# A change to a kernel

A Trainium2 kernel in raw Bass. Each change is traced through the code before it is run; then its result is given, and at the end why.

## The inputs

From the reference program:

~~~python
kernel_name = 'mk_prb_d2_jaxref_r4_2d0a06'
~~~

The reference program's inputs, by name, type and shape:

~~~text
L0_attn_seq_embeddings: float32 [8, 1024, 256]
L0_attn_in_proj_w: float32 [1024, 256]
L0_attn_conv_w: float32 [512, 1, 4]
L0_attn_conv_b: float32 [512]
L0_attn_x_proj_w: float32 [96, 512]
L0_attn_dt_proj_w: float32 [512, 64]
L0_attn_dt_proj_b: float32 [512]
L0_attn_A_log: float32 [512, 16]
L0_attn_D: float32 [512]
L0_attn_out_proj_w: float32 [256, 512]
L0_attn_ffn_w1: float32 [1024, 256]
L0_attn_ffn_b1: float32 [1024]
L0_attn_ffn_w2: float32 [256, 1024]
L0_attn_ffn_b2: float32 [256]
L0_ffn_scores: float32 [1024, 8]
L0_ffn_expert_weights: float32 [1024, 2]
L0_ffn_top_experts: int32 [1024, 2]
L0_ffn_w1: float32 [256, 2048]
L0_ffn_w2: float32 [2048, 256]
L1_attn_qkv_w: float32 [256, 768]
L1_attn_qkv_b: float32 [768]
L1_attn_w1_write: float32 [256, 64]
L1_attn_w2_write: float32 [256, 64]
L1_attn_w1_read: float32 [256, 64]
L1_attn_w2_read: float32 [256, 64]
L1_attn_memv_w: float32 [256, 256]
L1_attn_memv_b: float32 [256]
L1_attn_memg_w: float32 [256, 16]
L1_attn_memg_b: float32 [16]
L1_attn_mem_scale: float32 [16]
L1_attn_out_w: float32 [256, 256]
L1_attn_out_b: float32 [256]
L1_attn_J: float32 [6, 6]
L1_attn_decays: float32 [16]
L1_ffn_W1: float32 [1024, 256]
L1_ffn_b1: float32 [1024]
L1_ffn_W2: float32 [256, 1024]
L1_ffn_b2: float32 [256]
L1_ffn_scale: float32 []
~~~

## The kernel

This version passes the check below. Parts that the changes do not touch are left out, as marked.

~~~python
from contextlib import ExitStack
import concourse.bass as bass
from concourse import mybir
F32 = mybir.dt.float32
F32R = mybir.dt.float32r
BF16 = mybir.dt.bfloat16
ALU = mybir.AluOpType
ACT = mybir.ActivationFunctionType
AX_X = mybir.AxisListType.X
P = 128
B, S, D = 8, 1024, 256
NT = S // P
KD = D // P
HALF = 512
NC = S // HALF
TC = HALF // P
DI, NS, DTR, NCONV = 512, 16, 64, 4
# ... lines 18 to 21 left out
H, DH, NG = 16, 16, 8
# ... lines 23 to 28 left out
FCH = 3
# ... lines 30 to 32 left out
FR = 7 * H
# ... lines 34 to 50 left out
def ring_plan(units, orders=None):
    plan, owner, turn = {}, {}, {"a": {}, "v": {}}
# ... lines 53 to 61 left out
    for n, (name, banks, drainers) in enumerate(units):
        need = {"a": 0, "v": 0}
        for bank in banks:
# ... lines 65 to 67 left out
        for bank in banks:
            owner[bank] = mine
        assert name not in plan
        plan[name] = (banks, n + 1, need, mine)
# ... lines 72 to 79 left out
MD = MI // ND
# ... lines 81 to 149 left out
        for unit in side_units(i):
# ... lines 151 to 167 left out
    tasks, before = {}, {}
    def add(engine, unit, length, tick, *after, late=None):
        kind = (engine, unit[0])
        tasks[(engine,) + unit] = (length, tick, [a for a in after + (before.get(kind),) if a],
                                    LATE[engine] if late is None else late)
        before[kind] = (engine,) + unit
# ... lines 174 to 248 left out
    for unit, start, _ in side_times():
        kind, j, last = unit[0], unit[1], unit[-1]
        after = {
            "xt": lambda: [("a", "norm", j, TC * unit[2] + TC - 1), ("p", "res", NC * (j - 1) + unit[2], TC - 1),
                           ("p", "xm", NC * (j - 1) + unit[2], MI - 1),
                           only(j == 1, ("p", "mh", MOE_PASSES - NC + unit[2], MF - 1))],
            "xm": lambda: [("a", "xt", j // NC, j % NC, KD - 1), ("p", "cv", j - 1, MI - 1), ("p", "m", j - 3, KD - 1)],
            "cv": lambda: [("a", "xm", j, last)],
# ... lines 257 to 315 left out
    for name, (length, tick, after, late) in tasks.items():
# ... lines 317 to 332 left out
def places(unit, width_of):
    out, at = [], 0
    for one in unit:
        out.append((one, at, width_of(*one)))
        at += width_of(*one)
    return out, at
def exps_plan():
    plan, at, out = {}, 0, []
    for g in range(PAIRS):
        for n, unit in enumerate(EXP_UNITS):
# ... lines 343 to 346 left out
            last = max(len(OUT_UNITS) * g + k + 1 for k, (tiles, ch) in enumerate(OUT_UNITS)
# ... lines 348 to 353 left out
def exps_of(g, jt, ch):
    for n, unit in enumerate(EXP_UNITS):
        for one, off, width in places(unit, exp_width)[0]:
            if one == (jt, ch):
                at, both, _ = EXPS_AT[g, n]
                return at, both // 2, off, width
def last_exp(g):
    return ("st", g, len(EXP_UNITS) - 1)
WIDE_BANKS = ([4, 5], [6, 7], [0, 1])
# ... lines 363 to 369 stand in the diff
           "wo": 0.61, "mt": 0.25, "ot": 0.96}
LEAD = 18
LAG = 3
SPANS = {"early": (-40, -27), "late": (-25, 5), "second": (-4, 31), "mlp": (21, 75), "close": (4, 30)}
def scores_length(unit, width_of):
    return sum(max(0.12, width_of(*one) / 2230) for one in unit)
# ... lines 376 to 378 left out
def layer1_tasks():
    tasks, before, place = {}, {}, {}
    def add(engine, unit, length, tick, *after, late=None):
        kind = (engine, unit[0])
        tasks[(engine,) + unit] = (length, tick, [a for a in after + (before.get(kind),) if a],
                                    LATE[engine] if late is None else late)
        before[kind] = (engine,) + unit
    def spread(units, first, span):
        total, at = sum(LENGTH[u[0]] for u in units), 0.0
        for u in units:
            place[u] = first + span[0] + (span[1] - span[0]) * at / total
            at += LENGTH[u[0]]
    def dense(unit, *after, a=(), v=()):
        kind = unit[0]
        add("p", unit, LENGTH[kind], place[unit], *after)
        if kind in EMPTY_A:
            add("a", unit, EMPTY_A[kind], place[unit], ("p",) + unit, *a)
        if kind in EMPTY_V:
            add("v", unit, EMPTY_V[kind], place[unit], (("a" if kind in ("xt", "qk", "pa", "pb") else "p"),) + unit, *v)
    def tiles(*kind):
        return [kind + (c, k) for c in range(NC) for k in range(KD)]
    def project(n):
        for u, (i, c) in enumerate([(i, c) for i in range(2) for c in range(NC)]):
            old = (n, u // 2 - 1, u % 2) if u > 1 else (n - 1, 1, u % 2)
            dense(("qk", n, i, c), ("v", "xt", n // 2, c, KD - 1), ("v", "weights_lo", 0), a=[("s", "save") + old] if n or u > 1 else [])
# ... lines 404 to 409 left out
        for n, unit in enumerate(MAX_UNITS):
# ... lines 411 to 419 left out
        for n, unit in enumerate(EXP_UNITS):
# ... lines 421 to 437 left out
    for b in range(B):
        first = b * ROW
        spread(tiles("xt", b) + [("qk", 2 * b, i, c) for i in range(2) for c in range(NC)], first, SPANS["early"])
        spread([u for c in range(NC) for u in
                [(kind, b, t) for t in range(TC * c, TC * (c + 1)) for kind in ("pa", "pb")] + [("lt", b, c), ("jw", b, c)]
                + [(kind, b, c, ch) for ch in range(FCH) for kind in ("fw", "fr")] + [("ms", b, c, i) for i in range(2)]],
               first, SPANS["late"])
        spread([("qk", 2 * b + 1, i, c) for i in range(2) for c in range(NC)], first, SPANS["second"])
        spread([(kind, b, r) for kind in ("e1", "e2") for r in range(4)]
               + [u for q in range(-1, NQ) for u in [("f1", b, q + 1, i) for i in range(MF // 2) if q + 1 < NQ]
# ... lines 448 to 450 left out
    for b in range(B):
        start = place["xt", b, 0, 0]
        add("s", ("fetch", b), 0.6, start - 20, ("p", "ms", b - 1, NC - 1, 1) if b else None, late=10.4)
# ... lines 454 to 462 left out
        for i in range(2):
            add("s", ("rows", b, i), 3.3, start - 8, ("v", "split", b), ("p", "e2", b - 1, 3) if b else None,
                late=3.0)
        for c, k in [u[2:] for u in tiles("xt", b)]:
            gone = [("p", "f1", b - 1, 2 * c + 1, MF // 2 - 1), ("p", "qk", 2 * b - 1, 1, c), ("p", "pb", b - 1, TC if c == 0 else NT - 1)]
            dense(("xt", b, c, k), ("v", "normal", b, 2 * c + 1), *(gone if b else ()))
        project(2 * b)
        project(2 * b + 1)
        for c in range(NC):
            for t in range(TC * c, TC * (c + 1)):
                n = NT * b + t
# ... lines 474 to 481 stand in the diff
            add("v", ("square", b, c), 1.86, at, ("v", "lines", b, TC * c + TC - 1),
                ("g", "feat_w", n // NC, n % NC) if n >= 0 else None)
            add("a", ("length", b, c), 2.9, at, ("v", "square", b, c))
            add("v", ("unit", b, c), 2.29, at, ("a", "length", b, c))
            dense(("lt", b, c), ("v", "unit", b, c))
            dense(("jw", b, c), ("a", "lt", b, c))
            free = ("p", "fr", b, c - 1, FCH - 1) if c else None
            add("g", ("feat_r", b, c), 4.15, at, ("v", "unit", b, c), free)
            add("g", ("feat_w", b, c), 4.14, at, ("a", "jw", b, c), free)
            for ch in range(FCH):
                dense(("fw", b, c, ch), ("g", "feat_w", b, c))
                dense(("fr", b, c, ch), ("g", "feat_r", b, c), ("p", "fw", b, c, ch),
                      v=[("v", "fw", b, c, ch), ("v", "split", b)] + ([("p", "ms", b, c - 1, 1)] if c else []))
            for ch in range(1, FCH):
                add("g", ("sum", b, c, ch), 1.22, place["fr", b, c, ch] + 1, ("v", "fr", b, c, ch))
            for i in range(2):
                dense(("ms", b, c, i), ("g", "sum", b, c, FCH - 1))
            add("a", ("logistic", b, c), 0.95, place["ms", b, c, 1], ("v", "ms", b, c, 1))
            add("v", ("gate", b, c), 2.1, place["ms", b, c, 1], ("a", "logistic", b, c), ("v", "pb", b, TC * c + TC - 1))
        for kind in ("e1", "e2"):
            for r in range(4):
                dense((kind, b, r), ("s", "rows", b, 1), ("p", "ms", b, NC - 1, 1), v=[("s", "up1" if kind == "e1" else "down1", b)])
        at = place["e1", b, 0]
        add("s", ("up1", b), 0.4, at - 12, ("p", "ms", b, NC - 1, 1), late=6.2)
        add("s", ("down1", b), 0.45, at - 12, ("p", "ms", b, NC - 1, 1), late=8.0)
# ... lines 507 to 509 left out
        add("s", ("resid", b), 0.45, at - 10, ("s", "store", b - 1, NT // 2 - 1) if b else None, late=5.4)
        add("v", ("bias", b), 2.2, at, ("s", "resid", b))
        for q in range(NQ):
            for i in range(MF // 2):
                dense(("f1", b, q, i), ("g", "below", b, i), ("p", "o", b, q - 2, TQ - 1) if q >= 2 else None)
            add("a", ("gelu", b, q), 4.5, place["f1", b, q, MF // 2 - 1] + 2, ("a", "f1", b, q, MF // 2 - 1))
            for t in range(TQ):
                dense(("o", b, q, t), ("a", "gelu", b, q), ("v", "e2", b, 3), v=[("v", "bias", b)])
        for c, k in [u[2:] for u in tiles("zt", b)]:
            dense(("zt", b, c, k), ("g", "join", NG * b + NG - 1))
        for i in range(NT // 2):
            dense(("wo", b, i), ("a", "zt", b, i // 2, KD - 1), v=[("v", "o", b, i, TQ - 1)])
            add("s", ("store", b, i), 0.5, place["wo", b, i], ("v", "wo", b, i), late=4.0)
    for g in range(PAIRS):
        pair(g)
    return tasks
# ... lines 526 to 532 stand in the diff
    if unit[1] in ("sm", "st"):
        wide = places(MAX_UNITS[unit[3]], max_width) if unit[1] == "sm" else places(EXP_UNITS[unit[3]], exp_width)
        return 1.1 * wide[1] / 2400 / length
    if unit[1] == "pv":
# ... lines 537 to 556 left out
def by_time(tasks, choices, pool_of, opens):
# ... lines 558 to 564 left out
    for name, (_, _, after, _) in tasks.items():
# ... lines 566 to 574 left out
    for _ in tasks:
# ... lines 576 to 602 left out
        length, _, _, late = tasks[name]
        end, e, unit = start + length, name[0], name[1:]
# ... lines 605 to 616 left out
        elif e in "av" and unit in banks:
# ... lines 618 to 623 left out
        for one in followers[name]:
# ... lines 625 to 632 left out
def all_tasks():
    tasks, late = layer0_tasks(), layer1_tasks()
    last, scanned = NH - 1, ("v", "gate", NH * ND - 1)
# ... lines 636 to 655 left out
    for name, (length, tick, after, wait) in late.items():
# ... lines 657 to 675 left out
    for unit in PE_ORDER:
        if unit in BANKS:
# ... lines 678 to 682 left out
def build(nc, x_in, w_in, p_in, moe1_in, moe2_in, resid, out):
    ctx = ExitStack()
    with ctx:
        def sb(name, shape, dt=F32, where=ctx):
            return where.enter_context(nc.sbuf_tensor(name, shape, dt))
        def sem(name):
            return ctx.enter_context(nc.semaphore(name))
# ... lines 690 to 694 left out
        def place(at, *buffers):
            views = []
            for name, shape, *dt in buffers:
                views.append(nc.alloc_sbuf_tensor_at(name, shape, dt[0] if dt else F32, offset=at))
                n = 4
                for extent in shape[1:]:
                    n *= extent
                at += -(-n // 32) * 32
            assert at <= arena_end, (at, arena_end)
            return views + [at]
# ... lines 705 to 707 left out
        ident = param("ident")
# ... lines 709 to 731 left out
        vals_cols = NT * H * VC1 + VP - VC1
        (qs, ks, exps, vals0, z0, parts, oT, rden, total, smax, smax2, gate_in, mem_in, gate8, l1_at) = place(
            arena_at, ("qs", [P, SLOTS, S], F32R), ("ks", [P, SLOTS, S], F32R), ("exps", [P, RING_COLS]),
            ("vals0", [P, vals_cols]), ("z0", [P, NT, D]), ("parts", [P, 2, 2, HALF], F32R), ("oT", [P, S]),
            ("rden", [P, NT, 2]), ("total", [P, NT, 2, VC1]), ("smax", [P, H, NT]), ("smax2", [P, 2, NT - TC, NC]),
            ("gate_in", [P, NT, H]), ("mem_in", [P, NT, H]), ("gate8", [P, NT]))
        l1_at = max(l1_at, early_at)
        OUT_AT = W_AT["out"][0]
        ln1_stats, ln1_mv, ln1_rstd, xn1, xT_hi, rows, later, w_hi, xT_lo, w_lo, body_at = place(
# ... lines 741 to 747 left out
            a, b = W_AT[name]
            return [part[:, a - L0_COLS:b - L0_COLS].rearrange("p (k n) -> p k n", k=k) for part in (w_hi, w_lo)]
        w_raw, _ = place(body_at - -(-4 * (OUT_AT - L0_COLS) // 32) * 32, ("w_raw", [P, OUT_AT - L0_COLS]))
# ... lines 751 to 758 stand in the diff
        g1_raw, _ = place(body_at + 4 * KD * FF, ("g1_raw", [P, KD, FF]))
        g1_hi, g1_lo, g2, h_at = place(body_at, ("g1_hi", [P, KD, FF], F32R), ("g1_lo", [P, KD, FF], F32R), ("g2", [P, MF, D]))
        h1, h1_end = place(h_at, ("h1", [P, 2, MF, QUARTER]))
# ... lines 762 to 764 left out
        xT, z, vals = (xT_hi, xT_lo), (z0, z1), (vals0, vals1)
        square, _ = place(lines_at, ("square", [P, TC, 2 * H, 6]))
# ... lines 767 to 841 left out
        setup1_v = sem("setup1_v")
# ... lines 843 to 851 left out
        drained_a = sem("drained_a")
        drained_v = sem("drained_v")
        xn_done = sem("xn_done")
        ln_var = sem("ln_var")
        ln_sqrt = sem("ln_sqrt")
        resid_in = sem("resid_in")
# ... lines 858 to 863 stand in the diff
        lines_done = sem("lines_done")
        feat_w_done = sem("feat_w_done")
        feat_r_done = sem("feat_r_done")
# ... lines 867 to 887 left out
        per_round = [chain_v, chain_a, chain_p, ring_filled, drained_a, drained_v]
        def claim(plan, unit):
            banks, _, need, _ = plan[unit]
            if need["a"]:
                nc.tensor.wait_ge(drained_a, need["a"])
# ... lines 893 to 895 left out
        def full(eng, plan, unit):
            banks, ready, _, _ = plan[unit]
            eng.wait_ge(ring_filled, ready)
            return ps[:, banks[0]:banks[-1] + 1, :].rearrange("p b n -> p (b n)")
        def drained(eng, plan, unit, who):
            eng.wait_ge(drained_a if who == "a" else drained_v, plan[unit][3][who])
# ... lines 902 to 907 left out
        def end_round(eng, leader=False):
            chain.update(v=0, a=0, p=0)
            eng.sem_inc(round_done, 1)
            if leader:
                eng.wait_ge(round_done, 5)
                for one in per_round + [round_done]:
                    eng.sem_clear(one)
# ... lines 915 to 932 left out
        def tokens(t, n=P, shift=1):
            return slice(shift + t * P, shift + t * P + n)
# ... lines 935 to 946 left out
        def _(sp):
# ... lines 948 to 966 left out
            def row_task(task):
# ... lines 968 to 987 left out
                elif kind == "again":
                    drained(sp, L0_PLAN, ("xt", min(b + 2, B - 1), NC - 1, KD - 1), "a")
# ... lines 990 to 998 left out
                elif kind == "fetch":
                    drained(sp, L0_PLAN, ("xt", b - 1, NC - 1, KD - 1), "a")
# ... lines 1001 to 1032 left out
            def attention_task(task):
# ... lines 1034 to 1070 left out
                elif kind == "save":
                    i, c = task[2:]
                    unit, half = parts[:, c, :, :], slice(c * HALF, (c + 1) * HALF)
                    for who in "av":
                        drained(sp, plan, ("qk", n, i, c), who)
                    for r, part in enumerate(((0, 0, 1), (0, 1, 0))[i]):
# ... lines 1077 to 1099 left out
                                     part.bitcast(F32)).then_inc(neg_in[n % SLOTS], 16)
                elif kind == "resid":
                    if n:
                        sp.wait_ge(out_left, 16 * (NT // 2) * n)
# ... lines 1104 to 1109 stand in the diff
                    sp.dma_start(out[n, 2 * i * P:(2 * i + 2) * P, :].rearrange("(t p) d -> p t d", p=P),
                                 x_row[:, 2 * i:2 * i + 2, :]).then_inc(out_left, 16)
            for task in SP_ORDER:
# ... lines 1113 to 1119 left out
        def _(pe):
            mm, tp = nc.tensor.matmul, nc.tensor.transpose
            def side(unit):
# ... lines 1123 to 1125 left out
                if kind == "xt":
                    c, k = unit[2], unit[3]
                    pe.wait_ge(norm_done, NT * j + TC * (c + 1))
                    for tt in range(TC):
                        last = tp(bank[:, tt * P:(tt + 1) * P], x_row0[:, TC * c + tt, k * P:(k + 1) * P], ident)
                elif kind == "xm":
                    m = unit[2]
                    drained(pe, L0_PLAN, ("xt", j // NC, j % NC, KD - 1), "a")
                    w = weight("in", KD)
                    for k in range(KD):
                        last = mm(bank, w[:, k, m * P:(m + 1) * P], xT0[:, k, half], start=(k == 0),
                                  stop=(k == KD - 1))
                elif kind == "cv":
# ... lines 1139 to 1141 left out
                    for k in range(NCONV):
                        last = mm(bank, taps[:, m, k, :], raw[:, m, k:k + HALF], start=(k == 0), stop=(k == NCONV - 1))
# ... lines 1144 to 1187 left out
                elif kind == "mh":
                    r, c = moe_part(j)
                    m = unit[2]
                    drained(pe, L0_PLAN, ("xt", 0, c, KD - 1), "a")
# ... lines 1192 to 1219 left out
            def add_y(j, e, u, d):
                slot = piece_of(j, e, u, d) % W_SLOTS
                for t in range(TC):
                    last = mm(acc_tile(t)[:, d * P:(d + 1) * P], heavy[:, slot, t * P:(t + 1) * P], ident,
                              is_transpose=True, start=(u == 0 and d == 0 and t % 2 == 0), stop=(u == NS),
                              skip_group_check=True)
# ... lines 1226 to 1251 left out
            def attend(e):
                kind, g = e[0], e[1]
                slot, use, b = g % SLOTS, g // SLOTS, g // NG
                if kind == "sm":
# ... lines 1256 to 1259 left out
                    for (it, ch), off, n in places(MAX_UNITS[e[2]], max_width)[0]:
                        for i in range(2):
                            head = slice(i * 64, i * 64 + 64)
                            last = mm(both[:, i * HALF + off:i * HALF + off + n], qs[head, slot, it * P:(it + 1) * P],
                                      ks[head, slot, ch * HALF:ch * HALF + n], start=True, stop=True,
                                      skip_group_check=True)
# ... lines 1266 to 1272 left out
                elif kind == "st":
# ... lines 1274 to 1276 left out
                    for (jt, ch), off, n in places(EXP_UNITS[e[2]], exp_width)[0]:
                        at = (ch + 1) * HALF - n
                        for i in range(2):
                            head = slice(i * 64, i * 64 + 64)
                            last = mm(both[:, i * HALF + off:i * HALF + off + n], ks[head, slot, jt * P:(jt + 1) * P],
                                      qs[head, slot, at:at + n], start=True, stop=True, skip_group_check=True)
                    last.then_inc(ring_filled, 1)
                elif kind == "pv":
# ... lines 1285 to 1293 left out
                    for place_of, jt in enumerate(crossing):
                        parity = place_of % 2
                        at, apart, off, n = exps_of(g, jt, ch)
                        for i in range(2):
                            tile = VP * (2 * parity + i)
                            first = (jt * H + 2 * (g % NG) + i) * VC1
                            last = mm(ps[tile:tile + VP, PV_BANK, HALF - n:], vals[b % 2][:, first:first + VP],
                                      exps[:, at + i * apart + off:at + i * apart + off + n], start=jt < 2,
                                      stop=jt >= TC * (ch + 1) - 2, skip_group_check=True)
                    last.then_inc(pt_read, 1)
                elif kind == "ot":
                    both = claim(plan, e)
                    pe.wait_ge(oT_done, NC * (g + 1))
                    for t in range(NT):
                        last = tp(both[:, t * P:(t + 1) * P], oT[:, t * P:(t + 1) * P], ident)
                    last.then_inc(ring_filled, 1)
            def dense(unit):
                kind, b = unit[0], unit[1]
                three = [(k, by, of) for k in range(KD) for by, of in ((0, 0), (0, 1), (1, 0))]
                if unit == ("xt", 0, 0, 0):
                    pe.wait_ge(y_gated, TC * NH * ND)
                elif unit == ("qk", 0, 0, 0):
# ... lines 1316 to 1323 stand in the diff
                    pe.wait_ge(xn_done, NT * b + TC * (c + 1))
                    for tt in range(TC):
                        last = tp(bank[:, tt * P:(tt + 1) * P], xn1[:, TC * c + tt, k * P:(k + 1) * P], ident)
                elif kind == "qk":
                    group, i, c = unit[1:]
                    b, g, w = group // 2, group % 2, weight_parts("qk")
                    drained(pe, plan, ("xt", b, c, KD - 1), "v")
                    for n, (k, by, of) in enumerate(three):
                        last = mm(bank, w[by][:, k, i * D + g * P:i * D + (g + 1) * P], xT[of][:, k, tokens(TC * c, HALF)],
                                  start=(n == 0), stop=(n == len(three) - 1))
                elif kind == "pa":
                    t, w = unit[2], weight_parts("ta")
                    drained(pe, plan, ("xt", b, t // TC, KD - 1), "v")
                    for n, (k, by, of) in enumerate(three):
                        last = mm(bank[:, 0:464], xT[of][:, k, tokens(t)], w[by][:, k, :], start=(n == 0),
                                  stop=(n == len(three) - 1))
# ... lines 1340 to 1350 stand in the diff
                    for tt in range(TC):
                        last = tp(bank[0:6 * H, tt * P:(tt + 1) * P],
                                  lines[:, c, tt, 0:H, :].rearrange("p h j -> p (h j)"), ident)
                elif kind == "jw":
                    drained(pe, plan, ("lt", b, unit[2]), "a")
                    for tt in range(TC):
                        last = mm(bank[:, tt * 96:(tt + 1) * 96], linesT[:, tt * P:(tt + 1) * P],
                                  param("jdiag")[0:96, :], start=True, stop=True)
                elif kind in ("fw", "fr"):
                    c, ch = unit[2:]
                    pe.wait_ge(feat_w_done if kind == "fw" else feat_r_done, NC * b + c + 1)
                    feat = feat_w if kind == "fw" else feat_r
                    for tt in range(TC):
                        last = tp(bank[0:FR, tt * P:(tt + 1) * P], feat[:, tt, ch * FR:(ch + 1) * FR], ident)
                elif kind == "ms":
                    c, i = unit[2:]
                    pe.wait_ge(prod_summed, (FCH - 1) * (NC * b + c + 1))
                    for j in range(2):
                        tt = 2 * i + j
                        last = mm(bank[:, j * H:(j + 1) * H], prod[:, 0, tt * P:(tt + 1) * P], param("sumpq")[0:FR, 0:H],
                                  start=True, stop=True)
                elif kind == "zt":
                    c, k = unit[2:]
                    pe.wait_ge(z_done, NG * (b + 1))
                    for tt in range(TC):
                        last = tp(bank[:, tt * P:(tt + 1) * P], z[b % 2][:, TC * c + tt, k * P:(k + 1) * P], ident)
# ... lines 1377 to 1396 left out
                elif kind == "f1":
                    q, i = unit[2:]
                    pe.wait_ge(g1_below, 4 * b + i + 1)
                    for j in range(2):
                        m = 2 * i + j
                        for n, (k, by, of) in enumerate(three):
                            last = mm(bank[:, j * QUARTER:(j + 1) * QUARTER], (g1_hi, g1_lo)[by][:, k, m * P:(m + 1) * P],
                                      xT[of][:, k, tokens(TQ * q, QUARTER)], start=(n == 0), stop=(n == len(three) - 1),
                                      skip_group_check=True)
# ... lines 1406 to 1422 left out
        def _(act):
            def f(out_, in_, func, **kw):
                return nc.scalar.activation(out_, in_, func, **kw)
# ... lines 1426 to 1432 left out
            f(neg_a[:, :], neg_a[:, :], ACT.Copy, scale=-1.0).then_inc(setup_a, 1)
# ... lines 1434 to 1438 left out
            def drain(unit):
                kind, j = unit[0], unit[1]
                bank = full(act, L0_PLAN, unit)
                if kind == "xt":
                    c, k = unit[2], unit[3]
                    f(xT0[:, k, c * HALF:(c + 1) * HALF], bank, ACT.Copy).then_inc(drained_a, 1)
                elif kind == "xm":
                    m = unit[2]
                    if m == 0 and j % NC == 0:
                        f(raw[:, :, 0:NCONV - 1], ident[:, 0:MI * (NCONV - 1)].rearrange("p (m k) -> p m k", m=MI),
                          ACT.Copy, scale=0.0).then_inc(pad_done, 1)
                    elif m == 0:
                        act.wait_ge(tail_done, j // NC + 1)
                        f(raw[:, :, 0:NCONV - 1], tail[:, :, :], ACT.Copy).then_inc(pad_done, 1)
                    f(raw[:, m, NCONV - 1:], bank, ACT.Copy).then_inc(drained_a, 1)
                    if m == MI - 1 and j % NC == 0:
# ... lines 1455 to 1457 left out
                        f(tail[:, :, :], raw[:, :, HALF:], ACT.Copy).then_inc(tail_done, 1)
                elif kind == "cv":
# ... lines 1460 to 1463 left out
                    f(xm[j % 2][:, m, :], bank, ACT.Identity, bias=param("convb")[:, m:m + 1]).then_inc(drained_a, 1)
                elif kind == "res":
                    f(gate[j % 2][:, unit[2], :], bank, ACT.Copy).then_inc(drained_a, 1)
                elif kind == "xd":
                    if j:
                        act.wait_ge(bc_saved, 16 * j)
                    f(xd_rows[:, :], bank[0:DTR + 2 * NS, :], ACT.Copy).then_inc(drained_a, 1)
                elif kind == "dl":
# ... lines 1472 to 1475 left out
                    f(delta[j % 2][:, m, :], bank, ACT.Identity, bias=param("dtb")[:, m:m + 1]).then_inc(drained_a, 1)
                elif kind == "yt":
                    act.wait_ge(tail_done, min((j + 2) // NC + 1, B))
                    f(yT[:, unit[2], :], bank, ACT.Copy).then_inc(drained_a, 1)
                elif kind == "m":
                    f(mT[:, unit[2], :], bank, ACT.Copy).then_inc(drained_a, 1)
                elif kind == "h":
                    m = unit[2]
                    f(h0[:, m, :], bank, ACT.Identity, bias=param("fb1")[:, m:m + 1]).then_inc(drained_a, 1)
                elif kind == "mh":
                    f(h0[:, unit[2], :], bank, ACT.Copy).then_inc(drained_a, 1)
            def task_of(task):
# ... lines 1488 to 1515 left out
                elif kind == "root":
# ... lines 1517 to 1519 left out
                    f(ln_minus[:, part], ln_mv[:, part, 0], ACT.Copy, scale=-1.0).then_inc(minus_done, 1)
# ... lines 1521 to 1547 left out
            def decay(k):
                j, e, n, d = k // STEPS, k // (NS * MD) % ND, k // MD % NS, k % MD
                act.wait_ge(softplus_done, deltas_done(j, e))
                if k >= banks:
# ... lines 1552 to 1556 left out
                    if old // STEPS % NC == 0 and not by_pool(old // MD % NS):
                        f(carry[:, old // (NS * MD) % ND, old // MD % NS, old % MD:old % MD + 1],
                          state_bank(old)[:, HALF - 1:HALF], ACT.Copy).then_inc(carried, 1)
                        act.wait_ge(carried, old // (NC * STEPS) * weighs_to(STEPS) + weighs_to(old % STEPS) + 1)
                f(state_bank(k), delta[j % 2][:, e * MD + d, :], ACT.Exp,
                  scale=neg_a[:, (e * MD + d) * NS + n:(e * MD + d) * NS + n + 1]).then_inc(decay_done, 1)
            plan = L1_PLAN
            def attention_task(task):
                kind, n = task[0], task[-1] if len(task) == 1 else task[1]
                if kind == "later":
                    act.wait_ge(y_gated, TC * NH * ND)
                    f(later[:, HALF - P:], param("mask"), ACT.Copy).then_inc(setup1_a, 1)
                elif kind == "st":
# ... lines 1570 to 1573 left out
                    f(exps[:, at:at + width].rearrange("p (i n) -> p i n", i=2), both, ACT.Exp,
                      scale=float(DH) ** -0.5).then_inc(drained_a, 1)
                elif kind == "mt":
# ... lines 1577 to 1579 left out
                    f(neg_hi, bank[0:2 * NT, 0:P], ACT.Copy, scale=-1.0).then_inc(drained_a, 1)
                elif kind == "turn":
# ... lines 1582 to 1585 left out
                    f(oT[:, ch * HALF:(ch + 1) * HALF], ps[:, PV_BANK, :], ACT.Copy).then_inc(oT_done, 1)
# ... lines 1587 to 1590 left out
                elif kind == "split":
                    act.wait_ge(xn_done, NT * n + 1)
                    act.wait_ge(setup1_p, 1)
                    if n:
                        act.wait_ge(rows_in, 192 * n)
                    f(split_hi, xn1[0:2 * NT + 2, 0, :], ACT.Copy).then_inc(split_done, 1)
# ... lines 1597 to 1603 stand in the diff
                    own = part_of_weights(n)
                    f(w_hi[:, own], w_raw[:, own], ACT.Copy).then_inc(weights_hi, 1)
                elif kind == "above":
                    r = task[2]
                    at = slice(r * D, (r + 1) * D)
                    drained(act, plan, ("e1", n, r), "v")
                    f(g1_hi[:, :, at], g1_raw[:, :, at], ACT.Copy).then_inc(g1_above, 1)
                elif kind == "qk":
# ... lines 1612 to 1616 left out
                    f(parts[:, c, 0, :], bank, ACT.Identity, bias=param("qkb")[:, col:col + 1]).then_inc(drained_a, 1)
                elif kind == "pa":
                    t = task[2]
# ... lines 1620 to 1629 stand in the diff
                elif kind == "lt":
                    f(linesT[:, :], full(act, plan, task)[0:6 * H, :], ACT.Copy).then_inc(drained_a, 1)
                elif kind == "jw":
                    f(jlines[:, :, :, :].rearrange("p t h j -> p (t h j)"), full(act, plan, task)[:, 0:TC * 6 * H],
                      ACT.Copy).then_inc(drained_a, 1)
                elif kind == "logistic":
                    c = task[2]
                    drained(act, plan, ("ms", n, c, 1), "v")
                    own = slice(TC * c, TC * (c + 1))
                    f(mem_in[:, own, :], mem_in[:, own, :], ACT.Exp, scale=-1.0).then_inc(ones_added, 1)
                    f(gate_in[:, own, :], gate_in[:, own, :], ACT.Exp, scale=-1.0).then_inc(ones_added, 1)
                    act.wait_ge(ones_added, 2 * (NC * n + c) + 1)
                    f(mem_in[:, own, :], mem_in[:, own, :], ACT.Identity, bias=heads, scale=heads).then_inc(sig_done, 1)
                    act.wait_ge(ones_added, 2 * (NC * n + c) + 2)
                    f(gate_in[:, own, :], gate_in[:, own, :], ACT.Copy, bias=1.0).then_inc(sig_done, 1)
                elif kind == "zt":
# ... lines 1646 to 1648 left out
                    f(zT[:, k, c * HALF:(c + 1) * HALF], full(act, plan, task), ACT.Copy).then_inc(drained_a, 1)
                elif kind == "f1":
# ... lines 1651 to 1655 left out
                    last.then_inc(drained_a, 1)
                elif kind == "gelu":
                    q = task[2]
                    drained(act, plan, ("f1", n, q, MF // 2 - 1), "a")
# ... lines 1660 to 1669 left out
        def _(dve):
# ... lines 1671 to 1765 left out
            V.tensor_scalar(param("sumpq")[0:FR, 0:H], param("sumpq")[0:FR, 0:H], 1.0, None, ALU.min).then_inc(setup_v, 1)
# ... lines 1767 to 1797 left out
            scale, rate, rates = param("scale"), param("decay")[0:FR, :], param("ew")[0:FR, 0:FCH]
# ... lines 1799 to 1835 left out
            def attention_task(task):
                kind, b = task[0], task[-1] if len(task) == 1 else task[1]
                if kind in ("sm", "mt", "ot"):
                    attend(task)
                elif kind == "zeros":
# ... lines 1841 to 1848 stand in the diff
                    for t in (2 * task[2], 2 * task[2] + 1):
                        V.bn_stats(ln1_stats[:, t, :], xn1[:, t, :]).then_inc(stats_seen, 1)
                elif kind == "spread":
                    dve.wait_ge(stats_seen, NT * (b + 1))
# ... lines 1853 to 1871 left out
                elif kind == "xt":
                    c, k = task[2:]
                    bank, at = full(dve, plan, task), tokens(TC * c, HALF)
                    drained(dve, plan, task, "a")
                    V.tensor_tensor(xT_lo[:, k, at], bank, xT_hi[:, k, at].bitcast(F32), ALU.subtract).then_inc(drained_v, 1)
                elif kind == "qk":
# ... lines 1878 to 1883 left out
                elif kind == "pa":
# ... lines 1885 to 1890 left out
                    V.tensor_tensor(into[:, :, 0:DH], bank[:, 0:D].rearrange(by_head, h=H),
                                    param("vb").rearrange(by_head, h=H), ALU.add).then_inc(vals_done, 1)
# ... lines 1893 to 1897 left out
                elif kind == "lines":
                    t = task[2]
                    dve.wait_ge(outer_done, NT * b + t + 1)
# ... lines 1901 to 1922 left out
                elif kind == "fw":
                    c, ch = task[2:]
                    bank = full(dve, plan, task)
                    if c == 0:
                        V.memset(gsum[:, ch, 0:1], 0.0).then_inc(gsum_set, 1)
                    else:
                        V.tensor_copy(gsum[:, ch, 0:1], gsum[:, ch, HALF:HALF + 1]).then_inc(gsum_set, 1)
                    dve.wait_ge(gsum_set, (b * NC + c) * FCH + ch + 1)
                    V.tensor_tensor_scan(gsum[:, ch, 1:], rate.broadcast_to([FR, HALF]), bank[0:FR, :],
                                         gsum[:, ch, 0:1], ALU.mult, ALU.add).then_inc(drained_v, 1)
                elif kind == "fr":
                    c, ch = task[2:]
                    bank = full(dve, plan, task)
                    drained(dve, plan, ("fw", b, c, ch), "v")
                    if c:
                        full(dve, plan, ("ms", b, c - 1, 1))
                    V.scalar_tensor_tensor(prod[:, ch, :], gsum[:, ch, 0:HALF], rates[:, ch:ch + 1], bank[0:FR, :], ALU.mult,
                                           ALU.mult)\
                        .then_inc(drained_v, 1)
                elif kind == "ms":
                    first = TC * task[2] + 2 * task[3]
                    V.tensor_tensor(mem_in[:, first:first + 2, :],
                                    full(dve, plan, task)[:, 0:2 * H].rearrange("p (t h) -> p t h", t=2),
# ... lines 1946 to 1956 left out
                elif kind == "e1":
# ... lines 1958 to 1960 left out
                    V.scalar_tensor_tensor(own, full(dve, plan, task).rearrange("p (k n) -> p k n", k=KD), scale, own,
                                           ALU.mult, ALU.add).then_inc(drained_v, 1)
                elif kind == "e2":
                    at = slice(task[2] * D // 4, (task[2] + 1) * D // 4)
                    outer_part = full(dve, plan, task).rearrange("p (e n q) -> p q e n", e=2, q=MF // 2)
                    dve.wait_ge(mlp1_down_in, 16 * (b + 1))
                    own = g2[:, :, at].rearrange("p (q e) n -> p q e n", e=2)
# ... lines 1968 to 1974 stand in the diff
                    bank = full(dve, plan, task)
                    dve.wait_ge(biased, b + 1)
                    V.tensor_tensor(x_row[:, t, :], bank[:, 0:D], x_row[:, t, :], ALU.add).then_inc(drained_v, 1)
# ... lines 1978 to 1996 left out
        def _(pool):
# ... lines 1998 to 2024 left out
            G.memset(const[:, 1:2], float(H)).then_inc(consts_set, 1)
# ... lines 2026 to 2041 left out
            def attention_task(task):
                kind, n = task[0], task[1]
                if kind == "clear":
# ... lines 2045 to 2053 left out
                    else:
                        if n == 5:
                            pool.wait_ge(x_kept, 16 * B)
                        one = vals[n - 4]
                        G.memset(one[:, NT * H * VC1:], 0.0)
                        ins = G.memset(one[:, 0:NT * H * VC1].rearrange("p (n d) -> p n d", d=VC1)[:, :, DH], 1.0)
# ... lines 2060 to 2080 left out
                    pool.wait_ge(joined1, n + 1)
                    part = z[b % 2][:, :, g * 2 * DH:(g + 1) * 2 * DH].rearrange("p t (h d) -> p t h d", h=2)
                    G.tensor_tensor(part, part, total[:, :, :, 0:DH], ALU.add)\
                        .then_inc(z_done, 1)
# ... lines 2085 to 2090 stand in the diff
                    right = pt2[:, t % TC, :].rearrange("p (l i) -> p l i", i=4)
                    G.tensor_tensor(outer[:, t % 2], left.unsqueeze(3).broadcast_to([P, 2 * H, 4, 4]),
                                    right.unsqueeze(2).broadcast_to([P, 2 * H, 4, 4]), ALU.mult).then_inc(outer_done, 1)
                elif kind == "sum":
                    c, ch = task[2:]
                    drained(pool, plan, ("fr", n, c, ch), "v")
# ... lines 2097 to 2099 left out
                elif kind in ("feat_r", "feat_w"):
                    c = task[2]
                    if c:
                        full(pool, plan, ("fr", n, c - 1, FCH - 1))
                    if kind == "feat_r":
                        pool.wait_ge(lines_done, NC * n + c + 1)
                        products(G, feat_r, lines[:, c, :, H:2 * H, :]).then_inc(feat_r_done, 1)
                    else:
                        drained(pool, plan, ("jw", n, c), "a")
                        products(G, feat_w, jlines[:, :, :, :]).then_inc(feat_w_done, 1)
# ... lines 2110 to 2190 left out
~~~

## The check

Each version is built for the chip and then run in the instruction-level simulator with its race detector on. The run must end, and the outputs must be finite and agree with the reference within bounds. A version can fail by a data race, a semaphore race, a deadlock, NaN or inf, wrong values, a read of memory that it has not written, or a refusal by the build. The simulator fills memory that was never written with NaN and refuses most reads of bytes that still belong to an earlier tile.

## Change 1, to the kernel above

~~~diff
--- before.py
+++ after.py
@@ -363,7 +363,7 @@
 DENSE_BANKS = ([3], [0], [1], [4], [5], [6], [7])
 PARTNER = {0: 1, 1: 0, 4: 5, 5: 4, 6: 7, 7: 6}
 PV_BANK = 2
-LENGTH = {"xt": 0.44, "qk": 1.40, "pa": 1.28, "pb": 1.40, "lt": 0.44, "jw": 0.89, "fw": 0.44, "fr": 0.44, "ms": 0.44,
+LENGTH = {"xt": 0.44, "qk": 1.40, "pa": 1.28, "pb": 0.92, "lt": 0.44, "jw": 0.89, "fw": 0.44, "fr": 0.44, "ms": 0.44,
           "zt": 0.44, "wo": 1.72, "e1": 0.23, "e2": 0.23, "f1": 1.46, "o": 3.44}
 EMPTY_A = {"xt": 0.48, "qk": 0.59, "pa": 0.33, "pb": 0.13, "lt": 0.5, "jw": 0.44, "zt": 0.49, "f1": 0.73, "mt": 0.25}
 EMPTY_V = {"xt": 0.6, "qk": 0.66, "pa": 0.42, "pb": 0.34, "fw": 1.36, "fr": 0.67, "ms": 0.11, "e1": 0.66, "e2": 0.66, "o": 0.34,
@@ -474,8 +474,13 @@
                 dense(("pa", b, t), ("v", "xt", b, t // TC, KD - 1), ("v", "weights_lo", 1), ("p", "o", b - 1, NQ - 1, TQ - 1) if b else None,
                       ("v", "gate", b - 1, NC - 1) if b else None, ("p", "zt", b - 2, NC - 1, KD - 1) if b > 1 else None,
                       a=[("g", "outer", (n - TC) // NT, (n - TC) % NT)] if n >= TC else [])
-                dense(("pb", b, t), ("p", "pa", b, t))
-                add("g", ("outer", b, t), 1.05, place["pb", b, t], ("a", "pb", b, t),
+                dense(("pb", b, t), ("p", "pa", b, t), a=[("s", "shift", b - 1, NC - 1)] if b else [])
+                if t % TC == TC - 1:
+                    add("s", ("shift", b, c), 0.8, place["pb", b, t], ("a", "pb", b, t),
+                        ("g", "outer", (n - TC) // NT, (n - TC) % NT) if n >= TC else None, late=2.2)
+            for t in range(TC * c, TC * (c + 1)):
+                n = NT * b + t
+                add("g", ("outer", b, t), 1.05, place["pb", b, t], ("s", "shift", b, c),
                     ("v", "lines", (n - 2) // NT, (n - 2) % NT) if n >= 2 else None)
                 add("v", ("lines", b, t), 0.6, place["pb", b, t], ("g", "outer", b, t))
             at, n = place["lt", b, c], NC * b + c - 1
@@ -526,7 +531,7 @@
 WINDOW, LOW = 3.413, 0.44
 ACTIVE0 = {"add": 1.2, "held": 1.2, "xt": 1.2, "yt": 1.2, "dl": 0.5, "mu": 0.0, "var": 0.0}
 ACTIVE = {"xt": 1.2, "zt": 1.2, "lt": 1.1, "fw": 1.1, "fr": 1.1, "ot": 1.2, "mt": 1.2, "jw": 0.72, "ms": 0.24, "e1": 0.03, "e2": 0.03,
-          "pb": 0.62, "f1": 0.92}
+          "f1": 0.92}
 def active_of(unit, length):
     if unit[0] != "L1":
         return ACTIVE0.get(unit[0], 1.0)
@@ -751,8 +756,8 @@
         split_hi, split_lo = rows[0:2 * NT + 2, 0, :], rows[96:98 + 2 * NT, 0, :]
         neg_hi, neg_lo = rows[32:32 + 2 * NT, 0, 0:P], rows[32:32 + 2 * NT, 0, P:]
         zero_rows = rows[80:82, 0, :]
-        pt1, pt2, outer, lines, norm, feat_w, feat_r, gsum, lines_at = place(
-            body_at, ("pt1", [P, TC, 2 * 4 * H]), ("pt2", [P, TC, 2 * 4 * H]), ("outer", [P, 2, 2 * H, 4, 4]),
+        pt1, pt2, ahead, outer, lines, norm, feat_w, feat_r, gsum, lines_at = place(
+            body_at, ("pt1", [P, TC, 2 * 4 * H]), ("pt2", [P, TC, 2 * 4 * H]), ("ahead", [P, NT + 1, 64]), ("outer", [P, 2, 2 * H, 4, 4]),
             ("lines", [P, 2, TC, 2 * H, 6]), ("norm", [P, TC * 2 * H]), ("feat_w", [P, TC, NPQ * H]),
             ("feat_r", [P, TC, NPQ * H]), ("gsum", [FR, FCH, 1 + HALF]))
         linesT, jlines, late_at = place(lines_at, ("linesT", [6 * H, HALF]), ("jlines", [P, TC, H, 6]))
@@ -858,6 +863,8 @@
         split_done = sem("split_done")
         rows_in = sem("rows_in")
         outer_done = sem("outer_done")
+        ahead_set = sem("ahead_set")
+        shifted = sem("shifted")
         lines_read = sem("lines_read")
         lines_sq = sem("lines_sq")
         lines_sqrt = sem("lines_sqrt")
@@ -1104,6 +1111,14 @@
                     else:
                         sp.wait_ge(x_kept, 16 * B)
                     sp.dma_start(x_row[:, :, :], resid[n + 1].rearrange("(t p) d -> p t d", p=P)).then_inc(resid_in, 16)
+                elif kind == "shift":
+                    c = task[2]
+                    drained(sp, plan, ("pb", n, TC * c + TC - 1), "a")
+                    sp.wait_ge(ahead_set, 1)
+                    if NC * n + c:
+                        sp.wait_ge(outer_done, TC * (NC * n + c))
+                    sp.dma_start(pt1[1:P, :, 0:64], ahead[0:P - 1, TC * c + 1:TC * (c + 1) + 1, :]).then_inc(shifted, 16)
+                    sp.dma_start(pt1[0:1, :, 0:64], ahead[P - 1:P, TC * c:TC * (c + 1), :]).then_inc(shifted, 16)
                 elif kind == "store":
                     i = task[2]
                     drained(sp, plan, ("wo", n, i), "v")
@@ -1316,8 +1331,6 @@
                     pe.wait_ge(weights_lo, 1)
                 elif unit == ("pa", 0, 0):
                     pe.wait_ge(weights_lo, 2)
-                elif unit == ("pb", 0, 0):
-                    pe.wait_ge(setup1_v, 2)
                 bank = claim(plan, unit)
                 if kind == "xt":
                     c, k = unit[2:]
@@ -1340,11 +1353,8 @@
                 elif kind == "pb":
                     t, w = unit[2], weight_parts("tb")
                     for n, (k, by, of) in enumerate(three):
-                        mm(bank[:, 0:D], xT[of][:, k, tokens(t)], w[by][:, k, 0:D], start=(n == 0),
-                           stop=(n == len(three) - 1), skip_group_check=True)
-                    for n, (k, by, of) in enumerate(three):
-                        last = mm(bank[:, D:D + 64], xT[of][:, k, tokens(t, shift=0)], w[by][:, k, D:D + 64],
-                                  start=(n == 0), stop=(n == len(three) - 1), skip_group_check=True)
+                        last = mm(bank[:, 0:D + 64], xT[of][:, k, tokens(t)], w[by][:, k, :], start=(n == 0),
+                                  stop=(n == len(three) - 1))
                 elif kind == "lt":
                     c = unit[2]
                     pe.wait_ge(lines_done, NC * b + c + 1)
@@ -1597,7 +1607,7 @@
                 elif kind == "xt":
                     c, k = task[2:]
                     if (n, c, k) == (0, 0, 0):
-                        act.wait_ge(setup1_v, 2)
+                        act.wait_ge(setup1_v, 1)
                     f(xT_hi[:, k, tokens(TC * c, HALF)], full(act, plan, task), ACT.Copy).then_inc(drained_a, 1)
                 elif kind == "weights_hi":
                     act.wait_ge(weights1_in, 16)
@@ -1620,10 +1630,15 @@
                     bank = full(act, plan, task)
                     if NT * n + t >= TC:
                         act.wait_ge(outer_done, NT * n + t - TC + 1)
+                    elif NT * n + t == 0:
+                        f(ahead[:, 0, :], ident[:, 0:64], ACT.Copy, scale=0.0).then_inc(ahead_set, 1)
                     f(pt1[:, t % TC, 64:128], bank[:, D:D + 64], ACT.Copy)
                     f(pt2[:, t % TC, :], bank[:, D + 64:D + 192], ACT.Copy).then_inc(drained_a, 1)
                 elif kind == "pb":
-                    f(pt1[:, task[2] % TC, 0:64], full(act, plan, task)[:, D:D + 64], ACT.Copy).then_inc(drained_a, 1)
+                    bank = full(act, plan, task)
+                    if n:
+                        act.wait_ge(shifted, 32 * NC * n)
+                    f(ahead[:, task[2] + 1, :], bank[:, D:D + 64], ACT.Copy).then_inc(drained_a, 1)
                 elif kind == "length":
                     act.wait_ge(lines_sq, NC * n + task[2] + 1)
                     f(norm[:, :], norm[:, :], ACT.Sqrt).then_inc(lines_sqrt, 1)
@@ -1841,8 +1856,6 @@
                     drained(dve, L0_PLAN, ("yt", NH - 2, MI - 1), "a")
                     drained(dve, L0_PLAN, ("res", NH - 1, TC - 1), "a")
                     drained(dve, L0_PLAN, ("dl", NH - 1, MI - 1), "a")
-                    for one in xT:
-                        V.memset(one[:, :, 0:1].bitcast(F32), 0.0).then_inc(setup1_v, 1)
                     V.tensor_tensor(param("outb"), param("outb"), param("gb2"), ALU.add).then_inc(setup1_v, 1)
                 elif kind == "stats":
                     dve.wait_ge(x_loaded, 16 * (b + 1))
@@ -1968,7 +1981,7 @@
                     V.scalar_tensor_tensor(own, outer_part, scale, own, ALU.mult, ALU.add).then_inc(drained_v, 1)
                 elif kind == "bias":
                     dve.wait_ge(resid_in, 16 * (b + 1))
-                    dve.wait_ge(setup1_v, 3)
+                    dve.wait_ge(setup1_v, 1)
                     V.tensor_tensor(x_row[:, :, :], x_row[:, :, :], wide(param("outb"), NT), ALU.add).then_inc(biased, 1)
                 elif kind == "o":
                     t = TQ * task[2] + task[3]
@@ -2085,6 +2098,7 @@
                 elif kind == "outer":
                     t = task[2]
                     drained(pool, plan, ("pb", n, t), "a")
+                    pool.wait_ge(shifted, 32 * (NC * n + t // TC + 1))
                     if NT * n + t >= 2:
                         pool.wait_ge(lines_read, NT * n + t - 1)
                     left = pt1[:, t % TC, :].rearrange("p (l i) -> p l i", i=4)
~~~

### Trace

1. The diff in order.
   - `LENGTH["pb"]` and the `ACTIVE` entry: the planner's model only.
   - Planner: new SP task `("shift", b, c)`. `outer` now comes after it, and `pb`'s ACT drain comes after the previous batch's last shift.
   - Placement: `ahead` [P, NT+1, 64] goes between `pt2` and `outer` at `body_at`.
   - Two semaphores, `ahead_set` and `shifted`.
   - SP: two DMAs from `ahead` into `pt1[:, :, 0:64]`.
   - PE: the `setup1_v` wait goes, and `pb` becomes one group over 320 columns at shift 1.
   - ACT: the `xt` wait drops to 1, `pa` sets slot 0 once, and `pb` drains into `ahead[:, t+1, :]`.
   - DVE: the memsets of xT column 0 go, and the `bias` wait drops to 1.
   - Pool: `outer` waits on `shifted`.

2. Index mapping. The old `pb` columns D:D+64 used `tokens(t, shift=0)`, so partition p of tile t held token 128t+p-1. Now `ahead[p, t+1]` holds token 128t+p.
   - For c=0, the first DMA gives pt1[p, tt] = ahead[p-1, tt+1], which is token 128tt+p-1.
   - The second gives pt1[0, tt] = ahead[127, tt], which is tile tt-1's last token, with slot 0 for tt=0.
   - For c=1, the sources are slots 5..8 and, for partition 0, slots 4..7. Slot 4 holds tile 3.
   
   The highest slot is 8 and the extent is 9. Shapes are [127,4,64] and [1,4,64] on both sides. The mapping is right provided that slot 0, partition 127, is zero for every batch.

3. PE group. `bank[:, 0:D + 64]` is 320 fp32, or 1280 bytes, inside one 2 KiB bank. The old text already read w columns up to D+64. There is one start and one stop over six matmuls. Columns 0:D keep their operands, so that part is unchanged.

4. Removed memsets. Does anything else read xT column 0? `pa`, `qk` and `f1` use `tokens` with its default shift of 1, whose first column is 1. Only the old `pb` used shift 0. `setup1_v` formerly reached 3 and now reaches 1 after the `outb` add. The printed waits, ACT `xt` at 1 and `bias` at 1, match that. The removed PE wait protected only the memset column. The `xt` ACT wait on 1 still follows the DVE waits of that task.

5. `shifted` counts. Each shift adds 32. Shift index s = NC*n+c waits `outer_done` >= TC*s when s>0. Outer number TC*s-1 itself waits `shifted` >= 32*s. So all earlier increments have landed before shift s is issued.
   - s=0: no wait on `outer_done`, and the first outer waits 32.
   - s=1: waits 4, and outers 4..7 wait 64.
   - s=15: waits 60, and the last outers wait 512.
   
   Both DMAs share one semaphore, but only the full 32 is awaited. The Trainium skill's DMA page says an intermediate value does not tell which bytes landed, and none is used here. No semaphore race appears.

6. Buffer reuse. SP writes pt1 0:64 after the earlier outers have finished reading. ACT writes pt1 64:128, which are disjoint bytes. ACT `pb` for batch n>0 waits `shifted` >= 64n, so both shifts of the previous batch have read `ahead`. Shift (n, c) reads after `drained` on pb(n, 4c+3), which follows the earlier ACT drains on the strict FIFO. Within a batch, pb(n, 4..7) write slots 5..8. Shift (n, 0) reads slots 1..4 and 0..3, so nothing overlaps.

7. Could this deadlock? shift(n,0) needs pb(n,3) and the previous outers. pa(n,4) on ACT needs outer(n,0), which needs shift(n,0). pb(n,3) precedes pa(n,4) on PE and ACT, so there is no cycle. The planner carries the same edges: at t=3, b=0, n-TC is -1 and None is given, while at t=7 it names outer(b,3). `SP_ORDER` is derived from these tasks. No cycle is visible.

8. First writer of `ahead`. At pa(0,0), ACT runs the Copy with scale 0.0 from `ident`, which is finite, and increments `ahead_set` to 1. SP waits for 1. For batch 0, slot 0 is zero and ordered.

9. Does slot 0 survive to batch 1? The code is `elif NT * n + t == 0:`, so the set happens once in the whole kernel. `ahead` lies at `body_at` plus pt1 (4·128·4 = 2048) plus pt2 (2048), so at body_at+4096, through +6400. Another placement starts at the same address: `g1_hi, g1_lo, g2, h_at = place(body_at, ("g1_hi", [P, KD, FF], F32R), ...`. The `above` task writes `g1_hi[:, :, at]` with at = r*D..(r+1)*D for r = 0..3, so FF is at least 1024. Its k=0 row is bytes 0..4095 and its k=1 row starts at 4096. Slot 0 (4096..4351) is therefore exactly g1_hi[:, 1, 0:64].

10. Timing of that overlap. `above` r=0 of batch 0 waits for e1's DVE drain, and `up1` follows the last `ms` of batch 0. These come after all batch 0 outers and before batch 1's pa, which follows o(0, last). ACT thus writes MLP weights over slot 0 on every schedule. In batch 1, pb drains rewrite slots 1..8 only. shift(1,0) then copies `ahead[127, 0, :]`, now g1_hi[127, 1, 0:64], into pt1[0, 0, 0:64]. Its wait `ahead_set` >= 1 was met long before. No printed line zeroes slot 0 again.

11. Is this a race? The g1_hi write is on ACT before pb(1,3), and SP waits for that drain, so the read is ordered. The bytes are written and finite, so there is no NaN. The buffers are raw aliased allocations rather than released tiles, so a refusal of the read is possible but less likely.

12. Effect. In the passing version token 0 had a zero predecessor, so its write line was zero. Now left (pt1) is nonzero weight data, the outer product is nonzero, and the line is normalised by `unit`. It enters feat_w and the decayed scan `gsum`, so it carries to later tokens of batches 1..7 through mem_in and the gate. The error is of unit size before the decay, not rounding.

13. Space. `ahead` adds 2304 bytes to the body. `place` asserts against `arena_end`, and the total cannot be formed from the printed lines. The semaphore total is likewise unseen.

14. Weighing. Counts, indices and order close. The one certain fault on every schedule is slot 0 being overwritten by g1_hi in batch 0 and read as zero padding from batch 1 on. The forecast is finite, wrong values, with a smaller chance that the simulator objects to the stale read or that space runs out.

Verdict before the run: it gives wrong values (chance of passing: 7 in 100).

### Result

The version read memory that it had not written, or went out of bounds.

~~~text
RuntimeError: Attempt to read data for sbuf tensor ahead_112 (id: 72) accessed memory that's potentially conflicting with
  - g1_hi_122 (line 703, 
~~~

## Trying a fix

Steps 9 and 10 found it: the refused read of `ahead_112` is `shift(1,0)` taking slot 0 after `above` wrote it as `g1_hi_122`; the message is cut after "line 703". Each batch needs a fresh zero and its own `ahead_set` count, safest after `pb`'s `shifted` wait.

~~~diff
--- before.py
+++ after.py
@@ -1115,5 +1115,5 @@
                     c = task[2]
                     drained(sp, plan, ("pb", n, TC * c + TC - 1), "a")
-                    sp.wait_ge(ahead_set, 1)
+                    sp.wait_ge(ahead_set, n + 1)
                     if NC * n + c:
                         sp.wait_ge(outer_done, TC * (NC * n + c))
@@ -1631,6 +1631,4 @@
                     if NT * n + t >= TC:
                         act.wait_ge(outer_done, NT * n + t - TC + 1)
-                    elif NT * n + t == 0:
-                        f(ahead[:, 0, :], ident[:, 0:64], ACT.Copy, scale=0.0).then_inc(ahead_set, 1)
                     f(pt1[:, t % TC, 64:128], bank[:, D:D + 64], ACT.Copy)
                     f(pt2[:, t % TC, :], bank[:, D + 64:D + 192], ACT.Copy).then_inc(drained_a, 1)
@@ -1639,4 +1637,6 @@
                     if n:
                         act.wait_ge(shifted, 32 * NC * n)
+                    if task[2] == 0:
+                        f(ahead[:, 0, :], ident[:, 0:64], ACT.Copy, scale=0.0).then_inc(ahead_set, 1)
                     f(ahead[:, task[2] + 1, :], bank[:, D:D + 64], ACT.Copy).then_inc(drained_a, 1)
                 elif kind == "length":
~~~

Slot 0 is zeroed at `pb(n,0)`, after both earlier shifts have read it and after the previous batch's `f1` reads of `g1_hi`. SP waits for count n + 1; the next increment comes after the shifts that waited. No space, drain count or planner edge changes. What remains is a fault the refusal hid, perhaps in buffers moved by the 2304 bytes of `ahead`; a pass is likely. Chance of passing: 82 in 100.

The patched version passed the check.

The run confirms that clearing slot 0 in each batch, with SP waiting for that batch's count, removes the refusal; the patched version was not run on a chip. The patch cures the fault and keeps the single 320-column group. It adds one small ACT copy per later batch. Of a batch's two shifts only `shift(n,0)` reads slot 0; `shift(n,1)` reads slots 4 to 8. The separate count may be more than is needed, since SP already waits for the drain of `pb(n, TC - 1)`, which follows the clear on ACT's queue. The clear could also stay at `pa(n,0)`, whose `outer_done` wait already follows both earlier shifts. No run tested the hunks apart.

## Why change 1 failed

The deciding rule is the stated check: the simulator refuses most reads of bytes that still belong to an earlier tile. A zero set once lasts only while nothing else writes its bytes.

Before the change, the padding was column 0 of `xT`, cleared by the memsets. `xT_hi` and `xT_lo` are placed below `body_at`, and the printed drains write them from column 1.

By the code, a chip would take weight values where zero padding is meant, so it would be harmed; not run.

The trace in hindsight. Step 11 went wrong. It says "The buffers are raw aliased allocations rather than released tiles, so a refusal of the read is possible but less likely." That assumed the ownership check applies only to released tiles. The check as printed "refuses most reads of bytes that still belong to an earlier tile", and here it caught aliased `place` buffers. Ordering the read after the overwrite does not help, and the refusal comes before any output can be compared. Step 14 therefore ranked the later symptom above the earlier one.

Step 9 derives only "at least 1024" for `FF` and then uses exactly 1024. The wait `4 * b + i + 1` over `MF // 2` units supports `MF` = 8 and so `FF` = 1024, so the addresses likely stand. The counts in steps 5 and 6 hold, and the patched version relies on them.

To carry over. When a change adds a buffer over memory shared by phases and initialises part of it once, check for each later read who last wrote those bytes and under which name; this simulator refuses most reads of bytes last written under another name, before wrong values can appear in the outputs.
